# A change to a kernel

A Trainium2 kernel in raw Bass. Each change is traced through the code before it is run; then its result is given, and at the end why.

## The inputs

The reference program's inputs, by name, type and shape:

~~~text
x: float32 [1, 1024, 128]
ctx_1024: float32 [1, 6404, 128]
itok_BxS_0_255: int32 [1, 1024]
L0_attn_key_in: float32 [8, 256, 128]
L0_attn_value: float32 [8, 256, 128]
L0_attn_qkv_w: float32 [384, 128]
L0_attn_qkv_b: float32 [384]
L0_attn_off_w: float32 [32, 128]
L0_attn_lin2_w: float32 [1, 32]
L0_attn_lin2_b: float32 [1]
L0_xattn_Wqkv: float32 [4, 384, 128]
L0_xattn_bqkv: float32 [4, 384]
L0_xattn_Wo: float32 [4, 128, 128]
L0_xattn_bo: float32 [4, 128]
L0_xattn_Wq_c: float32 [4, 128, 128]
L0_xattn_Wkv_c: float32 [4, 256, 128]
L0_xattn_Wo_c: float32 [4, 128, 128]
L0_xattn_Wg: float32 [4, 512, 128]
L0_xattn_Wu: float32 [4, 512, 128]
L0_xattn_Wd: float32 [4, 128, 512]
L0_xattn_n1: float32 [4, 128]
L0_xattn_n2: float32 [4, 128]
L0_xattn_n3: float32 [4, 128]
L0_xattn_nf: float32 [128]
L0_ffn_Wr: float32 [128, 8]
L0_ffn_br: float32 [8]
L0_ffn_W1: float32 [8, 128, 512]
L0_ffn_b1: float32 [8, 512]
L0_ffn_W2: float32 [8, 512, 128]
L0_ffn_b2: float32 [8, 128]
~~~

## The kernel

This version passes the check below. Parts that the changes do not touch are left out, as marked.

~~~python
from contextlib import ExitStack
import numpy as np
import concourse.bass as bass
from concourse import mybir
ALU = mybir.AluOpType
ACT = mybir.ActivationFunctionType
F32 = mybir.dt.float32
BF16 = mybir.dt.bfloat16
I32 = mybir.dt.int32
AX_X = mybir.AxisListType.X
P = 128
T = 1024
D = 128
NT = T // P
CH = 512
NCH = T // CH
TPC = CH // P
WINDOWS = (4, 16, 64, 32)
WH = len(WINDOWS)
# ... lines 20 to 23 left out
HD = D // H
QUADS = H // 4
# ... lines 26 to 31 left out
FT = F // P
# ... lines 33 to 35 left out
E = 8
TOPK = 2
CAP = 154
MF = 512
MT = MF // P
# ... lines 41 to 51 left out
R_COLS = R_EREV + E
# ... lines 53 to 55 left out
WB_O, WB_QC, WB_KC, WB_VC, WB_OC, WB_SM = 0, D, 2 * D, 3 * D, 4 * D, 5 * D
SM_BO, SM_N2, SM_N3 = 0, 1, 2
WB_G, WB_U, WB_DN = 5 * D + 3, 5 * D + 3 + F, 5 * D + 3 + 2 * F
WB_COLS = 5 * D + 3 + 3 * F
WW_Q, WW_K, WW_V, WW_BV, WW_OFF, WW_SM = 0, D, 2 * D, 3 * D, 4 * D, 4 * D + WD
WW_COLS = 4 * D + WD + 4
RT_W, RT_B, RT_B1 = 0, E, 2 * E
RT_COLS = 2 * E + E * MT
UNITS = [(g, c) for g in range(QUADS - 1) for c in range(NCH)] + [(QUADS - 1, 1), (QUADS - 1, 0)]
def attention_steps():
    maxima = []
    for u, (g, c) in enumerate(UNITS):
# ... lines 68 to 84 left out
    for u, (g, c) in enumerate(UNITS):
# ... lines 86 to 148 left out
def build(nc, x_t, seg_row, seg_col, consts, tables, win_w, mem_t, layer_a, layer_b, router, w1, w2,
          b2, nf, fill, out):
    ctx = ExitStack()
    def sb(name, shape, dt=F32):
        return ctx.enter_context(nc.sbuf_tensor(name, shape, dt))
    with ctx:
        ps = ctx.enter_context(nc.psum_tensor("ps", [P, 8, CH], F32))
# ... lines 156 to 167 left out
        wb = sb("wb", [P, WB_COLS])
        nf_col = sb("nf_col", [P, 1])
        x_res = sb("x_res", [P, T])
        x_dec = sb("x_dec", [P, T])
        h = sb("h", [P, T])
        cen = sb("cen", [P, T])
        sq = sb("sq", [P, T])
        rs = sb("rs", [P, T])
        big = sb("big", [P, 32 * T], BF16)
        q_x = big[:, 0:16 * T].rearrange("p (c h t) -> p c h t", c=NCH, h=H)
        k_x = big[:, 16 * T:32 * T].rearrange("p (c h t) -> p c h t", c=NCH, h=H)
        parts = sb("parts", [P, 2, 3, T], BF16)
        qk = sb("qk", [P, 2, T])
        tmp = sb("tmp", [P, 2, CH])
        v_aug = sb("v_aug", [P, NT, H, 32])
        prob = sb("prob", [P, 4, 2, CH])
# ... lines 184 to 196 left out
        def sem(name):
            if name not in names:
                names[name] = pool[len(names)]
            return names[name]
# ... lines 201 to 203 left out
        experts_got = ctx.enter_context(nc.semaphore("experts_got"))
        seg_i = tmp[:, 0, 0:NT].bitcast(I32)
        seg_r = qk[0:1, 0, :].bitcast(I32)
        seg_f = qk[0:1, 1, :]
# ... lines 208 to 212 left out
        def chain(eng, name):
            s, n = sem(name), [0]
            def link(ins):
                n[0] += 1
                ins.then_inc(s, 1)
                eng.wait_ge(s, n[0])
            return link
        def chunk(c):
            return slice(c * CH, (c + 1) * CH)
        def tile(t):
            return slice(t * P, (t + 1) * P)
        def norm(tag, src, dst, layer, eps, weight=None, made=None, order=range(NCH)):
            centred, squared, mean_ps, var_ps = (
                sem(tag + x) for x in ("_centred", "_squared", "_mean_ps", "_var_ps"))
            logged, root, ready = (sem(tag + x) for x in ("_logged", "_root", "_ready"))
            x = cen if layer else src
            def on_pe(pe):
                if layer:
                    for i, c in enumerate(order):
# ... lines 232 to 235 left out
                for i, c in enumerate(order):
                    pe.wait_ge(squared, i + 1)
                    nc.tensor.matmul(ps[:, 6 + c, :], mean_w, sq[:, chunk(c)], start=True,
                                     stop=True).then_inc(var_ps, 1)
            def on_act(act):
                for i, c in enumerate(order):
                    if layer:
                        act.wait_ge(centred, i + 1)
                    elif made is not None:
                        act.wait_ge(made, i + 1)
                    nc.scalar.activation(sq[:, chunk(c)], x[:, chunk(c)], ACT.Square).then_inc(squared, 1)
                for i, c in enumerate(order):
# ... lines 248 to 254 stand in the diff
            def on_dve(dve):
                if layer:
                    for i, c in enumerate(order):
                        dve.wait_ge(mean_ps, i + 1)
                        nc.vector.tensor_tensor(cen[:, chunk(c)], src[:, chunk(c)], ps[:, 4 + c, :],
                                                ALU.subtract).then_inc(centred, 1)
                    dve.wait_ge(centred, NCH)
                for i, c in enumerate(order):
                    dve.wait_ge(root, i + 1)
                    if weight is None:
                        nc.vector.tensor_tensor(dst[:, chunk(c)], x[:, chunk(c)], rs[:, chunk(c)],
                                                ALU.mult).then_inc(ready, 1)
                    else:
                        nc.vector.scalar_tensor_tensor(dst[:, chunk(c)], x[:, chunk(c)], weight,
                                                       rs[:, chunk(c)], ALU.mult, ALU.mult).then_inc(ready, 1)
            return (on_pe, on_act, on_dve, ready) if dst is not None else (on_pe, on_act, root)
        def load_phase(win):
            with phase() as block:
                got, cast = sem("got"), sem("cast")
# ... lines 274 to 302 left out
        def segments(v, link):
            v.wait_ge(loaded, 16 * 10)
            link(nc.vector.tensor_copy(seg_q[:, :], seg_i))
            for t in range(NT):
                nc.vector.tensor_scalar(mask_near[:, t, :], tab[:, R_IOTA:R_IOTA + NEAR],
                                        seg_q[:, t:t + 1], NEG, ALU.is_gt, ALU.mult)
# ... lines 309 to 311 left out
            link(nc.vector.tensor_scalar(flag[:, 2:3], flag[:, 0:1], float(NEAR - 1), None, ALU.is_gt))
# ... lines 313 to 315 left out
        def window_phase(win):
            q_m = [big[:, 2 * T * i:2 * T * (i + 1)].bitcast(F32) for i in range(WH)]
            k_t = big[:, 8 * T:10 * T].bitcast(F32)
            v_n = big[:, 10 * T:12 * T].bitcast(F32).rearrange("p (t d) -> p t d", t=NT)
            relu = big[:, 12 * T:14 * T].bitcast(F32)
            prob_q = [big[:, 14 * T + 2 * T * i:16 * T + 2 * T * i].bitcast(F32) for i in range(3)]
            hide = [big[:, (20 + i) * T:(21 + i) * T] for i in range(3)]
            off = big[0:WD, 24 * T:26 * T].bitcast(F32)
            prob_t = prob[:, :, :, :].rearrange("p a b c -> p (a b) c")
# ... lines 325 to 331 left out
            units = [(t, i) for t in range(NT) for i in range(WH)]
            with phase() as block:
                proj, proj_out = sem("proj"), sem("proj_out")
                relu_ok, off_ps, off_ok, z_ps, dx_ok = (sem(x) for x in ("relu_ok", "off_ps", "off_ok", "z_ps", "dx_ok"))
                norm_pe, norm_act, norm_dve, h_ok = norm("norm", x_res, h, True, eps5)
                hide_ok, s_ps, p_ok, p_n = sem("hide_ok"), sem("s_ps"), sem("p_ok"), sem("p_n")
                m_ok, pt_ps, pt_ok, o_ps, o_ok = (sem(x) for x in ("m_ok", "pt_ps", "pt_ok", "o_ps", "o_ok"))
                groups = []
                for n, (t, i) in enumerate(units):
# ... lines 341 to 343 left out
                by_unit = {n: [g for g in groups if g[1] == n] for n in range(len(units))}
                @block.tensor
                def _(pe):
                    norm_pe(pe)
                    pe.wait_ge(h_ok, NCH)
                    pe.wait_ge(loaded, 16 * 10)
                    for j, col in enumerate((WW_K, WW_Q)):
                        for c in range(NCH):
                            nc.tensor.matmul(ps[:, 2 * j + c, :], win[:, col:col + D], h[:, chunk(c)],
# ... lines 353 to 367 left out
                    def scores(n):
                        t, i = units[n]
# ... lines 370 to 390 left out
                    def values(n):
                        t, i = units[n]
# ... lines 393 to 407 left out
                    for n in range(len(units) + 1):
                        if n + 2 < len(units):
                            scores(n + 2)
                        if n < len(units):
# ... lines 412 to 415 left out
                def _(act):
# ... lines 417 to 422 left out
                    for i in range(WH):
                        for c in range(NCH):
                            ins = nc.scalar.activation(q_m[i][:, chunk(c)], ps[:, 2 + c, :], ACT.Identity,
                                                       bias=bq_m[:, i:i + 1], scale=head_mask[:, i:i + 1])
# ... lines 427 to 431 left out
                    nc.scalar.activation(dx[:, 0, :], ps[:, 6, 0:NT], ACT.Sigmoid,
                                         bias=win[:, WW_SM + 3:WW_SM + 4]).then_inc(z_ps, 1)
                    nc.scalar.preload_act_table_set(LN_EXP)
                    def exps(n):
                        t, i = units[n]
# ... lines 437 to 444 left out
                        nc.scalar.activation(prob_q[n % 3][:, 0:w], src, ACT.Exp, bias=wbias[:, n:n + 1],
                                             scale=scale, accum_out=wsum[:, n:n + 1]).then_inc(p_ok, 1)
# ... lines 447 to 454 left out
                    for n in range(len(units) + 1):
                        if n < len(units):
# ... lines 457 to 460 left out
                def _(dve):
# ... lines 462 to 464 left out
                    link(nc.vector.tensor_scalar(bq_m[:, :], head_mask, win[:, WW_SM:WW_SM + 1], None, ALU.mult))
                    dve.wait_ge(proj, 2)
                    link(nc.vector.tensor_scalar(k_t[:, :], ps[:, 0:2, :].rearrange("p a b -> p (a b)"),
                                                 win[:, WW_SM + 1:WW_SM + 2], None, ALU.add))
# ... lines 469 to 471 left out
                    for c in range(NCH):
                        nc.vector.tensor_tensor(v_n[:, TPC * c:TPC * (c + 1), :],
                                                ps[:, 4 + c, :].rearrange("p (t d) -> p t d", t=TPC), bv,
                                                ALU.add).then_inc(proj_out, 1)
# ... lines 476 to 480 left out
                    def hide_keys(n):
# ... lines 482 to 485 left out
                        nc.vector.tensor_scalar(hide[n % 3][:, 0:w], rel[:, 0:w], dx[:, 1 + i, t:t + 1], None,
                                                ALU.is_gt).then_inc(hide_ok, 1)
                    def maxima(n):
# ... lines 489 to 496 left out
                        nc.vector.tensor_scalar(wbias[:, n:n + 1], wmax[:, 0, n:n + 1], -scale, None,
                                                ALU.mult).then_inc(m_ok, 1)
                    def normalise(n):
# ... lines 500 to 503 left out
                        nc.vector.tensor_scalar(prob_q[n % 3][:, 0:w], prob_q[n % 3][:, 0:w], wrec[:, n:n + 1],
                                                None, ALU.mult).then_inc(p_n, 1)
                    def add_out(t):
                        dve.wait_ge(o_ps, WH * (t + 1))
                        nc.vector.tensor_tensor(x_res[:, tile(t)], x_res[:, tile(t)], ps[:, 6 + t % 2, 0:P],
                                                ALU.add).then_inc(o_ok, 1)
# ... lines 510 to 522 left out
        def self_attention_phase(layer):
# ... lines 524 to 528 left out
            with phase() as block:
                wb_ok, proj, roped, took = sem("wb_ok"), sem("proj"), sem("roped"), sem("took")
                part1, part2, part3 = sem("part1"), sem("part2"), sem("part3")
                rest = sem("rest")
                spread = [sem(f"spread{c}") for c in range(NCH)]
                v_ps, v_ok = sem("v_ps"), sem("v_ok")
                ring_in, ring_out = sem("ring_in"), sem("ring_out")
                max_ok = sem("max_ok")
                max_split = sem("max_split")
                max_rows = [sem(f"max_rows{u % 2}") for u in range(len(UNITS))]
                score_in, prob_ok, value_ok = sem("score_in"), sem("prob_ok"), sem("value_ok")
                ot_ok = sem("ot_ok")
                turned, taken, made = sem("turned"), sem("taken"), sem("made")
                norm_pe, norm_act, norm_dve, h_ok = norm(
# ... lines 543 to 563 left out
                def _(pe):
# ... lines 565 to 586 left out
                    for s in steps:
# ... lines 588 to 640 left out
                        else:
# ... lines 642 to 648 left out
                            for j in range(4):
                                mm = nc.tensor.matmul(ps[32 * j:32 * j + 32, 7, q0 - c * CH:CH],
                                                      v_aug[:, kb, 4 * g + j, :],
                                                      prob[:, 2 * (item % 2) + j // 2, j % 2, 0:width],
# ... lines 653 to 656 left out
                    for i, c in enumerate((1, 0)):
# ... lines 658 to 660 left out
                        nc.tensor.matmul(ps[:, made_bank[c], :], wb[:, WB_O:WB_O + D], o_d[:, chunk(c)],
                                         start=True, stop=True).then_inc(made, 1)
                @block.scalar
                def _(act):
                    norm_act(act)
                    for n in range(4):
                        c, i = n // 2, n % 2
                        act.wait_ge(roped, n + 1)
                        nc.scalar.copy(parts[:, i, 0, chunk(c)], qk[:, i, chunk(c)]).then_inc(part1, 1)
                        if n:
                            c, i = (n - 1) // 2, (n - 1) % 2
                            act.wait_ge(rest, n)
                            nc.scalar.copy(parts[:, i, 1, chunk(c)], qk[:, i, chunk(c)]).then_inc(part2, 1)
                    act.wait_ge(rest, 4)
                    nc.scalar.copy(parts[:, 1, 1, chunk(1)], qk[:, 1, chunk(1)]).then_inc(part2, 1)
                    for s in steps:
                        if s[0] == "score":
# ... lines 678 to 684 left out
                            nc.scalar.activation(prob[:, 2 * (item % 2) + pair, :, 0:width],
# ... lines 686 to 693 left out
                    for i, c in enumerate((1, 0)):
# ... lines 695 to 697 left out
                def _(pool_):
                    for n in range(4):
                        c, i = n // 2, n % 2
                        pool_.wait_ge(part2, n + 1)
                        nc.gpsimd.tensor_tensor(parts[:, i, 2, chunk(c)], qk[:, i, chunk(c)],
                                                parts[:, i, 1, chunk(c)], ALU.subtract).then_inc(part3, 1)
                @block.vector
                def _(dve):
                    link = chain(dve, "dve_step")
                    norm_dve(dve)
                    def rope(n):
# ... lines 709 to 712 left out
                        nc.vector.scalar_tensor_tensor(tmp[:, 0, :], ps[:, 4 * c + 2 * i, :], b,
                                                       cos_t[:, chunk(c)], ALU.add, ALU.mult
                                                       ).then_inc(took, 1)
                        nc.vector.scalar_tensor_tensor(tmp[:, 1, :], ps[:, 4 * c + 2 * i + 1, :], br,
                                                       sin_t[:, chunk(c)], ALU.add, ALU.mult
                                                       ).then_inc(took, 1)
                        dve.wait_ge(took, 2 * n + 2)
                        nc.vector.tensor_tensor(qk[:, i, chunk(c)], tmp[:, 0, :], tmp[:, 1, :],
                                                ALU.add).then_inc(roped, 1)
                        dve.wait_ge(roped, n + 1)
                    def remainder(n):
                        c, i = n // 2, n % 2
                        dve.wait_ge(part1, n + 1)
                        nc.vector.tensor_tensor(qk[:, i, chunk(c)], qk[:, i, chunk(c)],
# ... lines 727 to 733 left out
                    for c in range(NCH):
                        dve.wait_ge(v_ps, c + 1)
                        nc.vector.tensor_tensor(v_aug[:, TPC * c:TPC * (c + 1), :, 0:HD],
                                                ps[:, c, :].rearrange("p (t h d) -> p t h d", t=TPC, h=H), bv,
                                                ALU.add).then_inc(v_ok, 1)
                    for s in steps:
# ... lines 740 to 756 left out
                        elif s[0] == "maxT":
# ... lines 758 to 761 left out
                            link(nc.vector.tensor_scalar(part[0], src, -1.0, None, ALU.mult))
                            nc.vector.scalar_tensor_tensor(max_s[:, :], src, -1.0, part[0],
                                                           ALU.mult, ALU.subtract).then_inc(ring_out, 1)
# ... lines 765 to 768 left out
                        elif s[0] == "outT":
# ... lines 770 to 773 left out
                            nc.vector.tensor_tensor(dst, src[:, :, :, 0:HD],
                                                    den[:, :, :].unsqueeze(3).broadcast_to([P, TPC, 4, HD]),
                                                    ALU.mult).then_inc(ring_out, 1)
                            dve.wait_ge(ring_out, n + 1)
                    dve.wait_ge(wb_ok, 16)
                    for col, n, weight in ((WB_QC, D, SM_N2), (WB_G, 2 * F, SM_N3)):
                        nc.vector.tensor_scalar(wb[:, col:col + n], wb[:, col:col + n],
                                                wb[:, WB_SM + weight:WB_SM + weight + 1], None, ALU.mult)
                    for i, c in enumerate((1, 0)):
                        dve.wait_ge(made, i + 1)
                        nc.vector.scalar_tensor_tensor(x_dec[:, chunk(c)], ps[:, made_bank[c], :],
                                                       wb[:, WB_SM + SM_BO:WB_SM + SM_BO + 1],
                                                       x_dec[:, chunk(c)], ALU.add, ALU.add)
            end_phase()
        def linear_phase(src_n, weight, bias):
            with phase() as block:
                turned, taken, made = sem("turned"), sem("taken"), sem("made")
# ... lines 791 to 806 left out
                def _(dve):
                    for c in range(NCH):
                        dve.wait_ge(made, c + 1)
                        if bias is None:
                            nc.vector.tensor_tensor(x_dec[:, chunk(c)], x_dec[:, chunk(c)], ps[:, 2 + c, :], ALU.add)
                        else:
                            nc.vector.scalar_tensor_tensor(x_dec[:, chunk(c)], ps[:, 2 + c, :], bias,
                                                           x_dec[:, chunk(c)], ALU.add, ALU.add)
            end_phase()
        qc = qk[:, 0, :]
# ... lines 817 to 822 left out
        def near_phase():
            k_sb = mem_sb[:, 0:NEAR]
            e_q = [prob[:, i, 0, :] for i in range(3)]
            p_t = [prob[:, i, 1, :] for i in range(3)]
            mx = max_q[:, :, :, :].rearrange("p a b c -> p (a b c)")
            with phase() as block:
                q_ps, q_ok, kv_ps = sem("q_ps"), sem("q_ok"), sem("kv_ps")
                k_ok, v_ok = sem("k_ok"), sem("v_ok")
                s_ps, s_out, e_ok, n_ok = sem("s_ps"), sem("s_out"), sem("e_ok"), sem("n_ok")
                t_ps, t_ok, o_ps = sem("t_ps"), sem("t_ok"), sem("o_ps")
# ... lines 833 to 846 stand in the diff
                    def scores(t):
                        if t >= 2:
                            pe.wait_ge(s_out, t - 1)
                        nc.tensor.matmul(ps[:, t % 2, :], qc[:, tile(t)], k_bd[:, 0:H * NEAR], start=True,
                                         stop=False)
                        nc.tensor.matmul(ps[:, t % 2, :].rearrange("p (h k) -> p h k", h=H), id_b[:, :],
                                         mask_near[:, t, :].unsqueeze(1).broadcast_to([P, H, NEAR]),
                                         start=False, stop=True).then_inc(s_ps, 1)
# ... lines 855 to 876 left out
                    for c in range(NCH):
                        pe.wait_ge(t_ok, NT + c + 1)
                        nc.tensor.matmul(ps[:, 6 + c, :], wb[:, WB_OC:WB_OC + D], o_d[:, chunk(c)], start=True,
# ... lines 880 to 900 left out
                def _(dve):
# ... lines 902 to 904 left out
                    nc.vector.tensor_tensor(k_bd[:, 0:H * NEAR].rearrange("p (h k) -> p h k", h=H),
                                            k_sb.unsqueeze(1).broadcast_to([P, H, NEAR]),
                                            tab[:, R_HM16:R_HM16 + H].unsqueeze(2).broadcast_to([P, H, NEAR]),
                                            ALU.mult).then_inc(k_ok, 1)
                    nc.vector.tensor_tensor(v_bd, ps[:, 3, 0:D].unsqueeze(1).broadcast_to([P, QUADS, D]),
                                            tab[:, R_VMASK:R_VMASK + QUADS * D].rearrange("p (g n) -> p g n", g=QUADS),
                                            ALU.mult).then_inc(v_ok, 1)
                    for c in range(NCH):
                        dve.wait_ge(q_ps, c + 1)
                        dve.wait_ge(rs_ok, c + 1)
                        nc.vector.tensor_tensor(qc[:, chunk(c)], ps[:, c, :], rs[:, chunk(c)], ALU.mult
# ... lines 916 to 926 left out
                    def normalise(t):
# ... lines 928 to 930 left out
                        link(nc.vector.tensor_reduce(d, e3, AX_X, ALU.add))
                        link(nc.vector.reciprocal(d, d))
                        nc.vector.tensor_tensor(e3, e3, d.unsqueeze(2).broadcast_to([P, H, NEAR]),
                                                ALU.mult).then_inc(n_ok, 1)
# ... lines 935 to 940 left out
                    for c in range(NCH):
                        dve.wait_ge(o_ps, NT + c + 1)
                        nc.vector.tensor_tensor(x_dec[:, chunk(c)], x_dec[:, chunk(c)], ps[:, 6 + c, :], ALU.add)
            end_phase()
        def feed_forward_phase(layer):
            gate = [cen[:, 0:CH], cen[:, CH:T], o_t[:, :]]
            up_n = [qk[:, 0, 0:CH], qk[:, 0, CH:T], qk[:, 1, 0:CH]]
            hid = prob[:, :, :, :].rearrange("p a b c -> p a (b c)")
            units = [(c, f) for c in range(NCH) for f in range(FT)]
            with phase() as block:
                wa_ok, up, scaled, silu, hid_ok, down = (
                    sem(x) for x in ("wa_ok", "up", "scaled", "silu", "hid_ok", "down"))
                norm_pe, norm_act, rs_ok = norm("norm", x_dec, None, False, eps6)
# ... lines 954 to 959 left out
                def _(pe):
                    norm_pe(pe)
                    def ups(n):
                        c, f = units[n]
# ... lines 964 to 966 left out
                        nc.tensor.matmul(ps[:, b, :], wb[:, WB_G + f * P:WB_G + (f + 1) * P], x_dec[:, chunk(c)],
                                         start=True, stop=True).then_inc(up, 1)
                        nc.tensor.matmul(ps[:, b + 1, :], wb[:, WB_U + f * P:WB_U + (f + 1) * P], x_dec[:, chunk(c)],
                                         start=True, stop=True).then_inc(up, 1)
                    def downs(n):
                        c, f = units[n]
                        pe.wait_ge(hid_ok, n + 1)
                        mm = nc.tensor.matmul(ps[:, 6 + c, :], wb[:, WB_DN + f * D:WB_DN + (f + 1) * D],
# ... lines 975 to 977 left out
                    for n in range(len(units) + 2):
                        if n < len(units):
# ... lines 980 to 983 left out
                def _(act):
                    norm_act(act)
                    for n, (c, f) in enumerate(units):
                        act.wait_ge(scaled, 2 * n + 1)
                        nc.scalar.activation(gate[n % 3], gate[n % 3], ACT.Silu).then_inc(silu, 1)
                    nc.scalar.preload_act_table_set(LN_EXP)
                @block.vector
                def _(dve):
                    def scale(n):
                        c, f = units[n]
# ... lines 994 to 996 left out
                        for i, dst in enumerate((gate[n % 3], up_n[n % 3])):
                            dve.wait_ge(up, 2 * n + 1 + i)
                            nc.vector.tensor_tensor(dst, ps[:, 2 * (n % 3) + i, :], rs[:, chunk(c)],
                                                    ALU.mult).then_inc(scaled, 1)
                    for n in range(len(units) + 1):
                        if n < len(units):
                            scale(n)
                        if n:
                            c, f = units[n - 1]
                            dve.wait_ge(silu, n)
                            dve.wait_ge(scaled, 2 * n)
                            nc.vector.tensor_tensor(hid[:, f, chunk(c)], gate[(n - 1) % 3], up_n[(n - 1) % 3],
                                                    ALU.mult).then_inc(hid_ok, 1)
                    for c in range(NCH):
                        dve.wait_ge(down, c + 1)
                        nc.vector.tensor_tensor(x_dec[:, chunk(c)], x_dec[:, chunk(c)], ps[:, 6 + c, :], ALU.add)
            end_phase()
        def far_path():
            iota = tab[:, R_IOTA:R_IOTA + KEYS]
            k_far = prob[:, :, :, :].rearrange("p a b c -> p (a b c)")[:, 0:H * KEYS]
# ... lines 1017 to 1022 left out
            top = sq[:, 0:NT * H].rearrange("p (t h) -> p t h", t=NT)
            total = sq[:, NT * H:2 * NT * H].rearrange("p (t h) -> p t h", t=NT)
            new = sq[:, 2 * NT * H:2 * NT * H + 4]
            seg_r = sq[:, 3 * NT * H:3 * NT * H + NT]
            end_r = sq[:, 4 * NT * H:4 * NT * H + 1]
            hide_b = mem_b[:, 0:P]
            def start():
                with phase() as block:
                    q_ps = sem("q_ps")
                    norm_pe, norm_act, rs_ok = norm("norm", x_dec, None, False, eps6)
                    @block.tensor
                    def _(pe):
                        norm_pe(pe)
                        for c in range(NCH):
                            nc.tensor.matmul(ps[:, c, :], wb[:, WB_QC:WB_QC + D], x_dec[:, chunk(c)],
                                             start=True, stop=True).then_inc(q_ps, 1)
# ... lines 1039 to 1042 left out
                    def _(dve):
                        for c in range(NCH):
                            dve.wait_ge(q_ps, c + 1)
                            dve.wait_ge(rs_ok, c + 1)
                            nc.vector.tensor_tensor(qc[:, chunk(c)], ps[:, c, :], rs[:, chunk(c)], ALU.mult)
# ... lines 1048 to 1058 left out
            def block_phase(kb, sums):
                units = [(t, g) for t in range(NT) for g in range(QUADS)]
                with phase() as block:
                    mem_ok, kv_ps, kv_ok, hide_ok = (sem(x) for x in ("mem_ok", "kv_ps", "kv_ok", "hide_ok"))
                    s_ps, s_out, e_ok, t_ps, t_ok, o_ps, o_out = (
                        sem(x) for x in ("s_ps", "s_out", "e_ok", "t_ps", "t_ok", "o_ps", "o_out"))
# ... lines 1065 to 1069 left out
                    def _(pe):
                        pe.wait_ge(mem_ok, 16)
                        nc.tensor.matmul(ps[:, 0, 0:KEYS], wb[:, WB_KC:WB_KC + D], mem_sb[:, :], start=True,
                                         stop=True)
                        nc.tensor.matmul(ps[:, 1, 0:D], mem_sb[:, :], wb[:, WB_VC:WB_VC + D], start=True,
                                         stop=True).then_inc(kv_ps, 1)
                        pe.wait_ge(kv_ok, 1)
                        for n, (t, g) in enumerate(units):
# ... lines 1078 to 1096 left out
                            for j in range(4):
                                col = (4 * g + j) * HD
                                mm = nc.tensor.matmul(ps[:, 4, col:col + HD], pt_far[:, tile(j)],
                                                      v_far[:, col:col + HD], start=True, stop=True)
                            mm.then_inc(o_ps, 1)
                    @block.scalar
                    def _(act):
                        if sums:
                            for n in range(len(units)):
# ... lines 1106 to 1112 left out
                    def _(dve):
# ... lines 1114 to 1117 left out
                        link(nc.vector.tensor_tensor(
                            k_far.rearrange("p (h k) -> p h k", h=H),
                            e_far[:, 0:KEYS].unsqueeze(1).broadcast_to([P, H, KEYS]),
                            tab[:, R_HM16:R_HM16 + H].unsqueeze(2).broadcast_to([P, H, KEYS]), ALU.mult))
                        nc.vector.tensor_copy(new[:, 0:1], end_r).then_inc(kv_ok, 1)
                        link(nc.vector.tensor_scalar(pad, iota, end_r, NEG_PAD / NEG, ALU.is_gt, ALU.mult))
                        link(nc.vector.tensor_scalar(near_end, seg_r, -float(LOOKBACK), None, ALU.add))
                        for n, (t, g) in enumerate(units):
                            if g == 0:
                                link(nc.vector.tensor_scalar(hide, iota, seg_r[:, t:t + 1], None, ALU.is_gt))
# ... lines 1128 to 1132 left out
                                nc.vector.tensor_scalar(hide_b, hide, NEG, None, ALU.mult).then_inc(hide_ok, 1)
# ... lines 1134 to 1148 left out
                            link(nc.vector.tensor_reduce(new, e3, AX_X, ALU.add))
                            link(nc.vector.tensor_tensor(total[:, t, heads], total[:, t, heads], new, ALU.add))
                            if g == QUADS - 1:
                                dve.wait_ge(o_ps, n + 1)
                                nc.vector.tensor_tensor(o_n[:, t, :], o_n[:, t, :], ps[:, 4, 0:D],
                                                        ALU.add).then_inc(o_out, 1)
                        nc.vector.tensor_scalar(seg_r, seg_r, -float(KEYS), None, ALU.add)
                        nc.vector.tensor_scalar(end_r, end_r, -float(KEYS), None, ALU.add)
                end_phase()
            def finish():
                with phase() as block:
                    @block.vector
                    def _(dve):
# ... lines 1162 to 1164 left out
                        nc.vector.tensor_tensor(o4, o4, total.unsqueeze(3).broadcast_to([P, NT, H, HD]), ALU.mult)
                end_phase()
            start()
            for sums in (False, True):
                rewind()
                with nc.Fori(0, MEM_BLOCKS) as kb:
                    block_phase(kb, sums)
# ... lines 1172 to 1194 stand in the diff
            def wide(x):
# ... lines 1196 to 1202 stand in the diff
                parts_ok, t_ps, t_ok, r_ps, r_out = (sem(x) for x in ("parts_ok", "t_ps", "t_ok", "r_ps", "r_out"))
                g_ok, gt_ps = sem("g_ok"), sem("gt_ps")
                @block.sync
                def _(sp):
                    sp.dma_start(rt[:, :], router).then_inc(got, 16)
                    sp.dma_start(pick_f, tables[0:3 * E, R_COLS:R_COLS + E * P]).then_inc(got, 16)
                    sp.dma_start(b2_sb[:, :], b2).then_inc(got, 16)
                    for e in range(E):
                        sp.dma_start(exp_w[:, e, 0:MF], w1[e]).then_inc(experts_got, 16)
                        sp.dma_start(exp_w[:, e, MF:2 * MF], w2[e]).then_inc(experts_got, 16)
                @block.tensor
                def _(pe):
                    norm_pe(pe)
                    ln_pe(pe)
                    pe.wait_ge(h_ok, NCH)
                    pe.wait_ge(got, 16 * 3)
                    for t in range(NT):
# ... lines 1220 to 1225 stand in the diff
                            mm = nc.tensor.transpose(ps[0:3 * E, 1 + b, :].bitcast(BF16)[:, tile(t)],
# ... lines 1227 to 1232 stand in the diff
                            if n >= 2:
                                pe.wait_ge(r_out, n - 1)
                            for c in range(NCH):
                                mm = nc.tensor.matmul(ps[:, 4 + 2 * (n % 2) + c, :], rows[1 + k][:, tile(t)],
                                                      rows[0][:, chunk(c)], start=True, stop=True)
                            mm.then_inc(r_ps, 1)
                            n += 1
                    pe.wait_ge(g_ok, 1)
                    for t in range(NT):
                        mm = nc.tensor.transpose(ps[0:3 * E, 1, :].bitcast(BF16)[:, tile(t)],
                                                 bgate[:, t, :, :].rearrange("p a e -> p (a e)"), id_b[:, :])
                    mm.then_inc(gt_ps, 1)
                    for t in range(NT):
                        mm = nc.tensor.transpose(ps[0:E, 2 + t // TPC, tile(t % TPC)], gates_f[:, t, :], ident)
                    mm.then_inc(gt_ps, 1)
                @block.scalar
                def _(act):
                    norm_act(act)
# ... lines 1251 to 1256 stand in the diff
                    v = nc.vector
                    norm_dve(dve)
                    for c in range(NCH):
                        dve.wait_ge(n_ok, c + 1)
                        nc.vector.tensor_tensor(x_res[:, chunk(c)], x_res[:, chunk(c)], h[:, chunk(c)],
                                                ALU.add).then_inc(added, 1)
                    dve.wait_ge(added, NCH)
# ... lines 1264 to 1268 left out
                    link(v.tensor_tensor(prob_e, ps[:, 0, 0:NT * E].rearrange("p (t e) -> p t e", t=NT),
                                         rt[:, RT_B:RT_B + E].unsqueeze(1).broadcast_to([P, NT, E]), ALU.add))
# ... lines 1271 to 1273 left out
                    link(v.tensor_reduce(denom, prob_e, AX_X, ALU.add))
                    link(v.reciprocal(denom, denom))
                    link(v.tensor_tensor(prob_e, prob_e, wide(denom), ALU.mult))
                    for src, t_, tie, one in ((prob_e, top, tie1, one1), (rest, top2, tie2, one2)):
                        link(v.tensor_reduce(t_, src, AX_X, ALU.max))
                        link(v.tensor_tensor(best, src, wide(t_), ALU.is_equal))
                        link(v.tensor_tensor(cand, best, e_rev, ALU.mult))
                        link(v.tensor_reduce(tie, cand, AX_X, ALU.max))
                        link(v.tensor_tensor(one, e_rev, wide(tie), ALU.is_equal))
                        if src is prob_e:
                            link(v.scalar_tensor_tensor(rest, one1, -2.0, prob_e, ALU.mult, ALU.add))
                    link(v.tensor_tensor(chosen, one1, one2, ALU.add))
                    link(v.tensor_tensor(gates_s, prob_e, chosen, ALU.mult))
                    link(v.scalar_tensor_tensor(gates_s, chosen, -1.0, gates_s, ALU.add, ALU.add))
# ... lines 1288 to 1293 left out
                    for k, one in enumerate((one1, one2)):
                        link(v.tensor_copy(bone[k], one.unsqueeze(2).broadcast_to([P, NT, 3, E])))
                    v.memset(count, 0.0).then_inc(parts_ok, 1)
                    for b in range(3):
                        dve.wait_ge(t_ps, b + 1)
                        v.tensor_copy(rows[b], ps[0:3 * E, 1 + b, :].bitcast(BF16)).then_inc(t_ok, 1)
                    dve.wait_ge(parts_ok, 1)
                    n = 0
                    for k, g in enumerate((top, top2)):
                        for t in range(NT):
                            dve.wait_ge(r_ps, n + 1)
                            if n:
                                dve.wait_ge(r_out, n)
                            r = ps[:, 4 + 2 * (n % 2):6 + 2 * (n % 2), :].rearrange("p a b -> p (a b)")
# ... lines 1308 to 1321 stand in the diff
                    link(v.tensor_tensor(rank, count[:, 0], count[:, 1], ALU.add))
                    link(v.tensor_tensor(rank, rank, count[:, 2], ALU.add))
                    link(v.tensor_tensor(rank, rank, count[:, 3], ALU.add))
                    link(v.tensor_scalar(rank, rank, float(CAP), None, ALU.is_lt))
                    link(v.tensor_tensor(tie1, top, rank[:, 0], ALU.mult))
                    link(v.tensor_tensor(tie2, top2, rank[:, 1], ALU.mult))
                    link(v.tensor_tensor(cand, one1, wide(tie1), ALU.mult))
                    link(v.tensor_tensor(best, one2, wide(tie2), ALU.mult))
                    link(v.tensor_tensor(gates_f, cand, best, ALU.add))
                    split(bgate, gates_f)
                    v.tensor_copy(denom, denom).then_inc(g_ok, 1)
                    dve.wait_ge(gt_ps, 1)
                    v.tensor_copy(gate_rows[:, :], ps[0:3 * E, 1, :].bitcast(BF16))
                    dve.wait_ge(gt_ps, 2)
                    for c in range(NCH):
# ... lines 1337 to 1344 stand in the diff
                    sem(x) for x in ("up", "gate_ps", "gate_used", "silu", "hid_ok", "down", "done", "stored"))
                @block.sync
                def _(sp):
                    for c in range(NCH):
                        sp.wait_ge(done, c + 1)
                        sp.dma_start(out[:, chunk(c)], x_res[:, chunk(c)]).then_inc(stored, 16)
                    sp.wait_ge(stored, 16 * NCH)
                @block.tensor
                def _(pe):
                    pe.wait_ge(experts_got, 16 * 2 * E)
                    def ups(n):
                        c, e, f = units[n]
                        m = n // MT
                        if f == 0:
                            if m >= 2:
# ... lines 1360 to 1367 stand in the diff
                        c, e, f = units[n]
                        if e == 0 and f == 0:
                            nc.tensor.matmul(ps[:, 6 + c, :], b2_sb[:, :], gate_t[:, chunk(c)], start=True,
                                             stop=False)
                        pe.wait_ge(hid_ok, n + 1)
                        mm = nc.tensor.matmul(ps[:, 6 + c, :], exp_w[:, e, MF + f * D:MF + (f + 1) * D],
                                              gated[n % 3], start=False, stop=(e == E - 1 and f == MT - 1))
                        mm.then_inc(down, 1)
                    for n in range(len(units) + 2):
                        if n < len(units):
                            ups(n)
                        if n >= 2:
# ... lines 1380 to 1400 stand in the diff
                            nc.vector.tensor_tensor(x_res[:, chunk(c)], x_res[:, chunk(c)], ps[:, 6 + c, :],
                                                    ALU.add).then_inc(done, 1)
            end_phase()
        def decoder_input_phase():
            with phase() as block:
                filled = sem("filled")
                norm_pe, norm_act, norm_dve, _ = norm("norm", x_res, x_dec, True, eps5)
                first = SLOTS * HD
                @block.sync
                def _(sp):
                    for rows, n in ((big[:, 0:16 * T], ZERO_ROWS), (big[:, 16 * T:32 * T], ZERO_ROWS + 3)):
# ... lines 1412 to 1415 left out
                def _(pe):
                    norm_pe(pe)
# ... lines 1418 to 1424 left out
        win = wb[:, 0:WW_COLS]
# ... lines 1426 to 1442 left out
def constants():
# ... lines 1444 to 1455 left out
    tab = np.zeros((P, R_COLS + E * P), np.float32)
# ... lines 1457 to 1470 left out
    tab[:, R_EREV:R_EREV + E] = E - np.arange(E)
    for e in range(E):
        for a in range(3):
            tab[a * E + e, R_COLS + e * P:R_COLS + (e + 1) * P] = 1.0
    return con, tab
def layout(v):
    a = {k: np.asarray(x) for k, x in v.items()}
    con, tab = constants()
    col = lambda x: np.asarray(x).reshape(-1, 1)
# ... lines 1480 to 1489 left out
    order = (head * HD + f).ravel()
# ... lines 1491 to 1493 left out
    for n in range(LAYERS):
        w, b = a["L0_xattn_Wqkv"][n], a["L0_xattn_bqkv"][n]
        la[n] = np.concatenate(
            [w[order].T, w[swapped].T, w[D + order].T, w[D + swapped].T, w[2 * D:].T, wide(b[2 * D:]),
             col(a["L0_xattn_n1"][n]), col(b[order]), col(b[swapped]), col(b[D + order]), col(b[D + swapped])], 1)
        kv = a["L0_xattn_Wkv_c"][n]
        down = a["L0_xattn_Wd"][n].T.reshape(FT, P, D).transpose(1, 0, 2).reshape(P, FT * D)
        lb[n] = np.concatenate(
            [a["L0_xattn_Wo"][n].T, a["L0_xattn_Wq_c"][n].T, kv[:D].T, kv[D:].T, a["L0_xattn_Wo_c"][n].T,
             col(a["L0_xattn_bo"][n]), col(a["L0_xattn_n2"][n]), col(a["L0_xattn_n3"][n]),
# ... lines 1504 to 1506 left out
    router = np.concatenate([a["L0_ffn_Wr"], wide(a["L0_ffn_br"]),
                             a["L0_ffn_b1"].reshape(E * MT, P).T], 1)
    seg = a["itok_BxS_0_255"][0]
    return {
# ... lines 1511 to 1514 left out
        "w2": a["L0_ffn_W2"].reshape(E, MT, P, D).transpose(0, 2, 1, 3).reshape(E, P, MT * D),
        "b2": a["L0_ffn_b2"], "nf": col(a["L0_xattn_nf"]),
# ... lines 1517 to 1531 left out
~~~

## The check

Each version is built for the chip and then run in the instruction-level simulator with its race detector on. The run must end, and the outputs must be finite and agree with the reference within bounds. A version can fail by a data race, a semaphore race, a deadlock, NaN or inf, wrong values, a read of memory that it has not written, or a refusal by the build. The simulator fills memory that was never written with NaN and refuses most reads of bytes that still belong to an earlier tile. The race detector takes semaphore waits and drains, with what follows from them, as order. Queue order serves between TensorE's matmuls and transposes, except in the row-tile case below; on another engine it does not order a compute instruction's write after an earlier compute instruction's read, whatever the distance. It also counts as data races, when nothing orders them, two engines on one PSUM bank and 32-partition quadrant, reads included; two matmuls from different row tiles of one tiling mode into one bank and quadrant; and two Pool instructions in which different Q7 cores both read or both write the same 16 partitions, the cores being counted from each operand's start partition. A wait on an engine's compute instruction covers its earlier compute instructions. Most reads of SBUF or PSUM bytes last written under another tensor's name are refused, padding included.

## Change 1, to the kernel above

~~~diff
--- before.py
+++ after.py
@@ -248,7 +248,6 @@
                     act.wait_ge(var_ps, i + 1)
                     nc.scalar.activation(rs[:, chunk(c)], ps[:, 6 + c, :], ACT.Ln,
                                          bias=eps).then_inc(logged, 1)
-                for i, c in enumerate(order):
                     act.wait_ge(logged, i + 1)
                     nc.scalar.activation(rs[:, chunk(c)], rs[:, chunk(c)], ACT.Exp,
                                          scale=-0.5).then_inc(root, 1)
@@ -833,14 +832,14 @@
                 norm_pe, norm_act, rs_ok = norm("norm", x_dec, None, False, eps6)
                 @block.tensor
                 def _(pe):
-                    norm_pe(pe)
-                    for c in range(NCH):
-                        nc.tensor.matmul(ps[:, c, :], wb[:, WB_QC:WB_QC + D], x_dec[:, chunk(c)], start=True,
-                                         stop=True).then_inc(q_ps, 1)
                     nc.tensor.matmul(ps[:, 2, 0:NEAR], wb[:, WB_KC:WB_KC + D], mem4[:, 0:NEAR], start=True,
                                      stop=True).then_inc(kv_ps, 1)
                     nc.tensor.matmul(ps[:, 3, 0:D], mem4[:, :], wb[:, WB_VC:WB_VC + D], start=True,
                                      stop=True).then_inc(kv_ps, 1)
+                    norm_pe(pe)
+                    for c in range(NCH):
+                        nc.tensor.matmul(ps[:, c, :], wb[:, WB_QC:WB_QC + D], x_dec[:, chunk(c)], start=True,
+                                         stop=True).then_inc(q_ps, 1)
                     pe.wait_ge(q_ok, NCH)
                     pe.wait_ge(k_ok, 1)
                     pe.wait_ge(v_ok, 1)
@@ -1172,23 +1171,26 @@
             finish()
             linear_phase(o_n, wb[:, WB_OC:WB_OC + D], None)
         rt = sb("rt", [P, RT_COLS])
-        exp_w = big[:, :].bitcast(F32).rearrange("p (e n) -> p e n", e=E)
+        exp_w = big[:, 0:16 * T].bitcast(F32).rearrange("p (e n) -> p e n", e=E)
         gate_rows = sb("gate_rows", [3 * E, T], BF16)
         gate_t = sb("gate_t", [E, T])
         pick_e = sb("pick_e", [3 * E, E * P], BF16)
         b2_sb = sb("b2_sb", [E, D])
+        units = [(c, e, f) for c in range(NCH) for e in range(E) for f in range(MT)]
+        EARLY = 16
+        early_h = big[:, 16 * T:32 * T].bitcast(F32).rearrange("p (n t) -> p n t", n=EARLY)
         def route_phase():
             small = cen[:, 0:14 * NT * E].rearrange("p (n t e) -> p n t e", n=14, t=NT)
             prob_e, best, cand, one1, one2, rest, chosen, gates_s, gates_f, r1 = (small[:, i] for i in range(10))
             col = lambda i: small[:, 10, i, :]
             top, tie1, top2, tie2, denom = (col(i) for i in range(5))
             count = small[:, 11:13].rearrange("p n t e -> p (n t e)").rearrange("p (n k t) -> p n k t", n=8, k=TOPK)
-            rank = sq[:, 0:TOPK * NT].rearrange("p (k t) -> p k t", k=TOPK)
+            rank = rs[:, 2 * P:2 * P + TOPK * NT].rearrange("p (k t) -> p k t", k=TOPK)
             bpart = parts[:, 0, 0, 0:NT * 3 * E].rearrange("p (t a e) -> p t a e", t=NT, a=3)
             bone = [parts[:, 0, 1 + k, 0:NT * 3 * E].rearrange("p (t a e) -> p t a e", t=NT, a=3) for k in range(TOPK)]
             bgate = parts[:, 1, 0, 0:NT * 3 * E].rearrange("p (t a e) -> p t a e", t=NT, a=3)
             rows = [parts[0:3 * E, 1, 1, :], parts[0:3 * E, 1, 2, :], gate_rows[:, :]]
-            junk = qk[:, 1, :]
+            junk = [qk[:, 1, :], sq[:, :], rs[:, 0:P], rs[:, P:2 * P]]
             pick_f = qk[0:3 * E, 0, :]
             e_rev = tab[:, R_EREV:R_EREV + E].unsqueeze(1).broadcast_to([P, NT, E])
             tri, offd = tab[:, R_TRI:R_TRI + P], tab[:, R_OFFD:R_OFFD + P]
@@ -1196,7 +1198,7 @@
                 return x.unsqueeze(2).broadcast_to([P, NT, E])
             with phase() as block:
                 l_ps, l_ok, e_ok = sem("l_ps"), sem("l_ok"), sem("e_ok")
-                added = sem("added")
+                added, up, silu = sem("added"), sem("up"), sem("silu")
                 norm_pe, norm_act, norm_dve, n_ok = norm("norm", x_dec, h, False, eps6, nf_col[:, 0:1])
                 ln_pe, ln_act, ln_dve, h_ok = norm("ln", x_res, h, True, eps5, None, added)
                 got = sem("got")
@@ -1220,6 +1222,14 @@
                         mm = nc.tensor.matmul(ps[:, 0, E * t:E * (t + 1)], h[:, tile(t)], rt[:, RT_W:RT_W + E],
                                               start=True, stop=True)
                     mm.then_inc(l_ps, 1)
+                    for n in range(EARLY):
+                        c, e, f = units[n]
+                        if n == 0:
+                            pe.wait_ge(experts_got, 16 * 2 * E)
+                        if n >= 4:
+                            pe.wait_ge(silu, n - 3)
+                        nc.tensor.matmul(ps[:, 4 + n % 4, :], exp_w[:, e, f * P:(f + 1) * P], h[:, chunk(c)],
+                                         start=True, stop=True).then_inc(up, 1)
                     pe.wait_ge(parts_ok, 1)
                     for b, src in enumerate((bpart, bone[0], bone[1])):
                         for t in range(NT):
@@ -1227,6 +1237,7 @@
                                                      src[:, t, :, :].rearrange("p a e -> p (a e)"), id_b[:, :])
                         mm.then_inc(t_ps, 1)
                     pe.wait_ge(t_ok, 3)
+                    pe.wait_ge(silu, EARLY)
                     n = 0
                     for k in range(TOPK):
                         for t in range(NT):
@@ -1251,6 +1262,12 @@
                     ln_act(act)
                     act.wait_ge(l_ok, 1)
                     nc.scalar.activation(prob_e, best, ACT.Exp).then_inc(e_ok, 1)
+                    for n in range(EARLY):
+                        c, e, f = units[n]
+                        act.wait_ge(up, n + 1)
+                        col = RT_B1 + e * MT + f
+                        nc.scalar.activation(early_h[:, n, :], ps[:, 4 + n % 4, :], ACT.Silu,
+                                             bias=rt[:, col:col + 1]).then_inc(silu, 1)
                 @block.vector
                 def _(dve):
                     link = chain(dve, "dve_step")
@@ -1308,14 +1325,14 @@
                             gi = g[:, t:t + 1]
                             here = r[:, tile(t)]
                             if t:
-                                link(v.tensor_scalar(junk[:, 0:t * P], r[:, 0:t * P], gi, 0.0, ALU.is_ge, ALU.add,
-                                                     accum_out=count[:, 0, k, t:t + 1]))
+                                v.tensor_scalar(junk[0][:, 0:t * P], r[:, 0:t * P], gi, 0.0, ALU.is_ge, ALU.add,
+                                                accum_out=count[:, 0, k, t:t + 1])
                             if t < NT - 1:
-                                link(v.tensor_scalar(junk[:, 0:T - (t + 1) * P], r[:, (t + 1) * P:T], gi, 0.0,
-                                                     ALU.is_gt, ALU.add, accum_out=count[:, 1, k, t:t + 1]))
-                            link(v.scalar_tensor_tensor(junk[:, 0:P], here, gi, offd, ALU.is_gt, ALU.mult,
-                                                        accum_out=count[:, 2, k, t:t + 1]))
-                            v.scalar_tensor_tensor(junk[:, P:2 * P], here, gi, tri, ALU.is_equal, ALU.mult,
+                                v.tensor_scalar(junk[1][:, 0:T - (t + 1) * P], r[:, (t + 1) * P:T], gi, 0.0,
+                                                ALU.is_gt, ALU.add, accum_out=count[:, 1, k, t:t + 1])
+                            v.scalar_tensor_tensor(junk[2], here, gi, offd, ALU.is_gt, ALU.mult,
+                                                   accum_out=count[:, 2, k, t:t + 1])
+                            v.scalar_tensor_tensor(junk[3], here, gi, tri, ALU.is_equal, ALU.mult,
                                                    accum_out=count[:, 3, k, t:t + 1]).then_inc(r_out, 1)
                             n += 1
                     dve.wait_ge(r_out, n)
@@ -1337,8 +1354,7 @@
                         v.tensor_copy(gate_t[:, chunk(c)], ps[0:E, 2 + c, :])
             end_phase()
         def experts_phase():
-            units = [(c, e, f) for c in range(NCH) for e in range(E) for f in range(MT)]
-            act_h = [prob[:, i, 0, :] for i in range(3)]
+            act_h = [early_h[:, n, :] if n < EARLY else prob[:, n % 3, 0, :] for n in range(len(units))]
             gated = [prob[:, i, 1, :] for i in range(3)]
             with phase() as block:
                 up, gate_ps, gate_used, silu, hid_ok, down, done, stored = (
@@ -1360,8 +1376,10 @@
                                 pe.wait_ge(hid_ok, MT * (m - 1))
                             nc.tensor.matmul(ps[:, 3 + m % 2, :], pick_e[:, e * P:(e + 1) * P],
                                              gate_rows[:, chunk(c)], start=True, stop=True).then_inc(gate_ps, 1)
-                        if n >= 3:
-                            pe.wait_ge(silu, n - 2)
+                        if n < EARLY:
+                            return
+                        if n >= EARLY + 3:
+                            pe.wait_ge(silu, n - 2 - EARLY)
                         nc.tensor.matmul(ps[:, n % 3, :], exp_w[:, e, f * P:(f + 1) * P], h[:, chunk(c)],
                                          start=True, stop=True).then_inc(up, 1)
                     def downs(n):
@@ -1380,21 +1398,23 @@
                             downs(n - 2)
                 @block.scalar
                 def _(act):
-                    for n, (c, e, f) in enumerate(units):
-                        act.wait_ge(up, n + 1)
-                        if n >= 3:
+                    for n in range(EARLY, len(units)):
+                        c, e, f = units[n]
+                        act.wait_ge(up, n + 1 - EARLY)
+                        if n >= EARLY + 3:
                             act.wait_ge(hid_ok, n - 2)
                         col = RT_B1 + e * MT + f
-                        nc.scalar.activation(act_h[n % 3], ps[:, n % 3, :], ACT.Silu, bias=rt[:, col:col + 1]
+                        nc.scalar.activation(act_h[n], ps[:, n % 3, :], ACT.Silu, bias=rt[:, col:col + 1]
                                              ).then_inc(silu, 1)
                 @block.vector
                 def _(dve):
                     for n, (c, e, f) in enumerate(units):
-                        dve.wait_ge(silu, n + 1)
+                        if n >= EARLY:
+                            dve.wait_ge(silu, n + 1 - EARLY)
                         dve.wait_ge(gate_ps, n // MT + 1)
                         if n >= 3:
                             dve.wait_ge(down, n - 2)
-                        nc.vector.tensor_tensor(gated[n % 3], act_h[n % 3], ps[:, 3 + (n // MT) % 2, :],
+                        nc.vector.tensor_tensor(gated[n % 3], act_h[n], ps[:, 3 + (n // MT) % 2, :],
                                                 ALU.mult).then_inc(hid_ok, 1)
                         if e == E - 1 and f == MT - 1:
                             dve.wait_ge(down, n + 1)
~~~

### Trace

1. The hunks, in order.
   - Norm: `on_act` merges the Ln and Exp loops (`rs`, banks 6+c, `logged`, `root`).
   - Near phase: the two K/V matmuls (banks 2 and 3, `kv_ps`) move ahead of `norm_pe` and the q matmuls.
   - Buffers: `exp_w` shrinks to the first half of `big`, `early_h` takes the second, `units` moves out, `rank` moves from `sq` to `rs`, `junk` becomes four regions.
   - Route semaphores: `up` and `silu` are added.
   - Route PE: 16 early matmuls into banks 4 to 7, plus a wait on `silu` 16.
   - Route ACT: 16 Silu writes into `early_h`.
   - Route DVE: three `link` calls per rank unit go.
   - Experts: units 0 to 15 skip the up matmul and the Silu; counts shift by `EARLY`; `act_h` has one entry per unit.

2. Norm. Trip 0: wait `var_ps` 1, Ln on chunk order[0], wait `logged` 1, Exp, `root` 1. Trip 1: `var_ps` 2, Ln, `logged` 2, Exp, `root` 2. Could `var_ps` 2 depend on `root` 1? PE posts it after `squared` 2, and both Square instructions precede this loop. With `layer`, `centred` comes from DVE before any `root` wait. There is no cycle. Each Exp still waits on its own Ln, and the chunks are disjoint.

3. Near phase. The moved matmuls read `wb` at `WB_KC` and `WB_VC`, and `mem4`. The old order put them only behind `squared` waits. Those come from ACT Squares of `x_dec`, with `made` None, so the printed code gives no load order there. `WB_KC` is not among the columns DVE scales. `norm_pe` uses banks 6 and 7, q uses 0 and 1, K/V use 2 and 3, so banks stay apart. DVE takes q by `q_ps` c+1 and `rs_ok` c+1, its own semaphores.

4. Does a `kv_ps` wait lose cover? Formerly it also covered the norm matmuls' reads of `sq` and the q matmuls' reads of `x_dec`. Now it covers only K and V. The work behind it writes `k_sb` (in `mem_sb`), `k_bd` and `v_bd`. A fault needs `k_bd` or `v_bd` to lie in `sq` or `x_dec`; their definitions are left out, so nothing printed shows one. This stays a residual risk.

5. Sizes. `exp_w`: 16·1024 bf16 are 8192 fp32, over 8 experts 1024 each. The DMAs fill 0:512 and 512:1024; the last down read ends at 512 + 4·128 = 1024. `early_h`: 8192 fp32 over 16 gives 512 = `CH`. The halves are disjoint, and each is written and read under the name `big`. SBUF does not grow.

6. Names. Does outer `units` disturb other phases? Window, feed-forward and `block_phase` bind their own. In route's ACT function `col` becomes local; its printed uses follow the assignment, and the lambda's use is outside. Semaphores: route's printed names number 27 with `dve_step` and become 29. Self-attention's printed names already number 33 in one phase, so the pool is long enough. Names such as `made` start at zero in several phases, so `up` and `silu` starting at zero in experts fits that use.

7. Route PE, early part. PE has passed `h_ok` 2 and `got` 48. At n=0 it waits `experts_got` 256, which is 16 DMAs of 16 and the total of the sixteen loads; SP issues them with no printed wait. Units 0 to 15 are c=0, e=0..3, f=0..3. Bank 4+n%4: n=0..3 take 4,5,6,7 with no wait. Who last read those? DVE's subtract on 4,5 and ACT's Ln on 6,7. `h_ok` 2 comes after DVE waited `root` 2, and a wait on a compute instruction covers earlier compute instructions on its engine, so all those reads are ordered.

8. Reuse: n=4 waits `silu` 1, the Silu of unit 0 in bank 4. n=9 waits 6, which is unit 5 in bank 5. n=15 waits 12, unit 11 in bank 7. Then `pe.wait_ge(silu, EARLY)` precedes the rank matmuls in banks 4 to 7. The transposes before that use banks 1 to 3, while ACT reads only 4 to 7. Bank and quadrant conflicts close on these waits.

9. Can PE, ACT and DVE lock? ACT reaches Silu after `l_ok` 1, which DVE gives after logits, signalled by `l_ps` before the early matmuls. PE needs `silu` for a lower unit, ACT needs `up` for the same unit. DVE's `parts_ok` needs `e_ok`, posted before the first Silu. No cycle. Silu's bias in `rt` is ordered by `got` through PE's `up`. The loader of the Silu table is unseen, but experts used Silu with no printed preload, and the Trainium skill's ScalarE page says a back-end pass puts a load before each activation that needs one. No Ln or Exp follows in this phase.

10. Rank loop. Unit n writes `junk[0][:, 0:t*P]` in `qk[:,1]`, `junk[1]` in `sq`, `rs[:, 0:128]` and `rs[:, 128:256]`, and four distinct `count` elements. At t=0 only the last three run; at t=3 widths are 384 and 512; at t=7 the first is 896 and the second is skipped. Within a trip no two writes overlap and nothing reads `junk`. Inputs are PSUM, `top` or `top2`, and `tab`, at most one tensor in PSUM.

11. Do trips race on WAW? `if n: dve.wait_ge(r_out, n)` waits for trip n-1's last instruction, which covers its earlier three. For k=1, t=0 (n=8) `r_out` 8 stands. After the loop `r_out` 16 covers all `count` writes before `rank`. `count`'s memset is waited by `parts_ok` 1. PE's `r_out` n-1 covers all four reads of bank pair n%2. Removing `link` cannot leave `dve_step` counts off, since `link` itself counts.

12. New targets `sq` and `rs`. PE's last `sq` read is the ln variance matmul, before `var_ps`, then Ln, Exp, `root`, on which DVE waited. ACT's last `rs` write is that Exp. DVE's own `rs` reads in `ln_dve` precede many chained waits. `rank` at `rs[:, 256:272]` touches neither junk slice. Do accumulators of adjacent instructions mix? The VectorE page describes the accumulator form as a main instruction plus an accumulator read, each going through the engine in turn, and each has its own output address; no value is read back before `r_out` 16.

13. Experts PE. Unit 0: gate matmul to bank 3, then return. Unit 4: bank 4. Unit 8: wait `hid_ok` 4, and `downs` up to 5 are already issued. Unit 16: bank 1, 17: bank 2, 18: bank 0, no `silu` wait and no earlier user in the phase. Unit 19: `silu` 1, unit 16, bank 1. Unit 63: `silu` 45, unit 60. Right slot each time.

14. ACT starts at 16 with `up` 1; unit 19 waits `hid_ok` 17, DVE's read of unit 16 in prob slot 1. Unit 63 waits 61. DVE units 0 to 15 read `early_h` from the prior phase, whose writes PE waited on by `silu` 16. Unit 16 waits `silu` 1, unit 63 waits 48, the total. `gated[n % 3]` still waits `down` n-2. With `downs(n-2)` after `ups(n)`, unit 19's `ups` needs `silu` 1, which depends only on `up` 1, so nothing locks.

15. Values: the early Silu has the same weights, `h` chunk 0 and bias column `RT_B1 + e*MT + f`. `h` is not rewritten after `h_ok` in the printed code.

16. Weighing. The riskiest printed access is the early Silu and matmul traffic on banks 4 to 7, closed by `silu` n-3 and `silu` 16; next the unlinked junk writes, closed by `r_out` n. One remaining doubt is a hidden alias of `k_bd` or `v_bd` with `sq` or `x_dec`. The forecast is a pass.

Verdict before the run: it passes the check (chance of passing: 85 in 100).

### Result

The version passed the check.

## Why change 1 passed

A near version failed with a semaphore race:

~~~text
SemaphoreRace: PE (I-5995) waits for semaphore $145 experts_got >= 32, which can be met by SP (I-5954) (incremented it to 16), SP (I-5955) (incremented it to 32) and also by SP (I-5968) (incremented it to 240), SP (I-5969) (incremented it to 256): on hardware the wait may pass after either.
~~~

From that version to this one:

~~~diff
--- before.py
+++ after.py
@@ -1225,6 +1225,6 @@
                     for n in range(EARLY):
                         c, e, f = units[n]
-                        if f == 0:
-                            pe.wait_ge(experts_got, 16 * 2 * (e + 1))
+                        if n == 0:
+                            pe.wait_ge(experts_got, 16 * 2 * E)
                         if n >= 4:
                             pe.wait_ge(silu, n - 3)
~~~

The place most easily broken is the early expert block in route's PE program. It reads `exp_w` while the sixteen loads, all posting to one semaphore, may still be in flight. The passing version waits once, at `n == 0`, with `pe.wait_ge(experts_got, 16 * 2 * E)`. That is 256, and 16 DMAs of 16 add up to exactly 256, so only the full set can meet it.

The near version waited at `f == 0` for `16 * 2 * (e + 1)`. Its first wait, for 32, is the one in the message: SP's first two increments (to 16 and 32) can meet it, and so can the last two (240 and 256). Nothing orders the writes of the DMAs behind those increments, so 32 does not say that expert 0's `w1` and `w2` have landed.

The deciding rule is in the message, and the Trainium skill's DMA page supports it: DMAs finish on separate engines without order, and a count shared by DMAs in flight can fill from a later one.

The new traffic on banks 4 to 7 is held by `pe.wait_ge(silu, n - 3)` and `pe.wait_ge(silu, EARLY)`. The unlinked `junk` writes are held across trips by `dve.wait_ge(r_out, n)`, and within a trip by their separate regions.

The trace in hindsight. The forecast was right. Step 7 decided it, finding that 256 is "16 DMAs of 16 and the total of the sixteen loads", though it did not say why a smaller count would fail. Steps 8, 11 and 14 close the bank, `junk` and experts counts.

Step 6's count holds: self-attention's printed names, with the two `spread`, two `max_rows`, the norm's seven and `dve_step`, come to 33, so a pool that serves that phase also serves route's 29.

Steps 3 and 4 rested on left-out lines: what orders the `wb` and `mem4` loads, and where `k_bd` and `v_bd` lie. The pass settles both doubts for the check. Step 9 leaned on a back-end pass for the Silu table; what a chip does there is not run.

To carry over. When a change moves a consumer ahead among several DMAs that share one semaphore, check that it waits for the total of all DMAs on it whose increments are ordered neither after the wait nor after the increments it counts; short of that total, a count names no particular transfer.
